# A change to a kernel

A Trainium2 kernel in raw Bass. Each change is traced through the code before it is run; then its result is given, and at the end why.

## The inputs

The reference program's inputs, by name, type and shape:

~~~text
L0_attn_hidden_states: float32 [16, 256, 128]
L0_attn_Wq: float32 [128, 128]
L0_attn_bq: float32 [128]
L0_attn_Wk: float32 [128, 128]
L0_attn_bk: float32 [128]
L0_attn_Wv: float32 [128, 128]
L0_attn_bv: float32 [128]
L0_attn_W1: float32 [128, 128]
L0_attn_b1: float32 [128]
L0_attn_W2: float32 [128, 16]
L0_attn_b2: float32 [16]
L0_ffn_router_w: float32 [32, 128]
L0_ffn_router_bias: float32 [32]
L0_ffn_gate_w: float32 [32, 128, 128]
L0_ffn_up_w: float32 [32, 128, 128]
L0_ffn_down_w: float32 [32, 128, 128]
L0_ffn_sgate_w: float32 [512, 128]
L0_ffn_sup_w: float32 [512, 128]
L0_ffn_sdown_w: float32 [128, 512]
L1_attn_ln1_g: float32 [128]
L1_attn_ln1_b: float32 [128]
L1_attn_ln2_g: float32 [128]
L1_attn_ln2_b: float32 [128]
L1_attn_time_decay: float32 [128]
L1_attn_time_first: float32 [128]
L1_attn_time_mix_k: float32 [128]
L1_attn_time_mix_v: float32 [128]
L1_attn_time_mix_r: float32 [128]
L1_attn_att_Wk: float32 [128, 128]
L1_attn_att_Wv: float32 [128, 128]
L1_attn_att_Wr: float32 [128, 128]
L1_attn_att_Wo: float32 [128, 128]
L1_attn_cm_k: float32 [128]
L1_attn_cm_r: float32 [128]
L1_attn_ffn_Wk: float32 [512, 128]
L1_attn_ffn_Wr: float32 [128, 128]
L1_attn_ffn_Wv: float32 [128, 512]
L1_ffn_shared_w1: float32 [512, 128]
L1_ffn_shared_w2: float32 [128, 512]
L1_ffn_experts_w1: float32 [8, 512, 128]
L1_ffn_experts_w2: float32 [8, 128, 512]
L1_ffn_gate_w: float32 [8, 128]
~~~

## The kernel

This version passes the check below. Parts that the changes do not touch are left out, as marked.

~~~python
import itertools
from contextlib import ExitStack
import numpy as np
import concourse.bass as bass
from concourse import mybir
F32 = mybir.dt.float32
F32R = mybir.dt.float32r
BF16 = mybir.dt.bfloat16
I32 = mybir.dt.int32
ALU = mybir.AluOpType
ACT = mybir.ActivationFunctionType
AX = mybir.AxisListType
P = 128
NB, T = 16, 256
TILES = NB * T // P
GROUPS = 8
TPG = TILES // GROUPS
GW = TPG * P
BPG = GW // T
TPB = T // P
N = TILES * P
HEADS, HD = 16, 8
HR = 32
LO, HI = 16, 16
# ... lines 25 to 29 left out
ROWS0 = -(-(K0 * TILES // 2 + E0 - 1) // TPG) * GW
ROWS1 = -(-(K1 * TILES // 2 + E1 - 1) // TPG) * GW
# ... lines 32 to 38 left out
FROM = 1
NEVER = -1e38
OUTSIDE = -3e38
def at(tile, start, size=P):
    return tile[:, bass.ds(start, size)]
def pipelined(eng, n, step):
    assert n % 2 == 0
    step(0, 0)
    with eng.Fori(0, n // 2 - 1) as i2:
# ... lines 48 to 51 left out
def is_at(i, n):
    return isinstance(i, int) and i == n
def groups(eng, group):
    group(0, True)
    with eng.Fori(1, GROUPS) as g:
# ... lines 57 to 63 left out
class Chain:
    def __init__(self, eng, sem, base=0):
        self.eng, self.sem, self.base, self.n = eng, sem, base, 0
# ... lines 67 to 69 left out
    def wait(self):
        self.eng.wait_ge(self.sem, FROM + self.base + self.n)
# ... lines 72 to 74 left out
def build(nc, a, out):
    top = ExitStack()
    with top:
        def keep(name, cols, dt=F32, rows=P):
            return top.enter_context(nc.sbuf_tensor(name, [rows, cols], dt))
# ... lines 80 to 90 left out
        def plain_semaphore(name):
# ... lines 92 to 101 left out
        x_tok = keep("x_tok", N)
        y_tok = keep("y_tok", N)
        h_tok = keep("h_tok", N)
        ident = keep("ident", P)
        ones = keep("ones", P)
        stats = keep("stats", TILES * 6)
        mean = keep("mean", TILES)
        rstd = keep("rstd", TILES)
        spread = keep("spread", TILES)
        root_tmp = keep("root_tmp", 2 * TILES)
        g_stats, g_mv = keep("g_stats", TPG * 6), keep("g_mv", TPG * 2)
        g_rstd, g_var = (keep(n, TPG) for n in ("g_rstd", "g_var"))
        scale_y1, shift_y1, shift_x1 = (keep(n, TILES) for n in ("scale_y1", "shift_y1", "shift_x1"))
        rows_of0, weight0 = keep("rows_of0", TILES * K0, I32), keep("weight0", K0 * TILES)
        ys0 = nc.dram_tensor("e0_ys1", (ROWS0, P), F32, kind="Internal").ap()
        zeros = keep("zeros", P)
        sorted_rows = [[nc.dram_tensor(f"e{layer}_xs{i}", (n, P), F32, kind="Internal").ap() for i in range(2)]
                       for layer, n in enumerate((ROWS0, ROWS1))]
        rows_cleared = [nc.alloc_semaphore(f"e{layer}_rows_cleared") for layer in range(2)]
        def row_stats(dve, src, done):
            with dve.Fori(0, GROUPS) as g:
                for t in range(TPG):
                    nc.vector.bn_stats(at(stats, g * (TPG * 6) + t * 6, 6),
                                       at(src, g * GW + t * P)).then_inc(done, 1)
            dve.wait_ge(done, FROM + TILES)
# ... lines 127 to 194 left out
        def norm_rows(dve, src, dst, done, tiles=TPG):
            with dve.Fori(0, GROUPS) as g:
                for t in range(TPG):
                    last = nc.vector.tensor_scalar(
                        at(dst, g * GW + t * P), at(src, g * GW + t * P),
                        at(mean, g * TPG + t, 1), at(rstd, g * TPG + t, 1), ALU.subtract, ALU.mult)
                last.then_inc(done, 1)
        def residual_norm(dve, c, g, y, normed):
            group_root(c, y, g_stats, g_mv, g_rstd, g_var)
            for t in range(TPG):
                cols = slice(t * P, (t + 1) * P)
# ... lines 206 to 208 left out
        def residual_add(pool, g, normed, added):
            pool.wait_ge(normed, FROM + g + 1)
            nc.gpsimd.tensor_tensor(at(x_tok, g * GW, GW), at(x_tok, g * GW, GW),
                                    at(y_tok, g * GW, GW), ALU.add).then_inc(added, 1)
        def transposes(pe, src, banks, ready, done, evacuated):
            for g in range(GROUPS):
# ... lines 215 to 217 left out
                for t in range(TPG):
                    o = (g * TPG + t) * P
                    last = nc.tensor.transpose(banks[g % 2][:, t * P:(t + 1) * P], src[:, o:o + P], ident[:, :])
                last.then_inc(done, 1)
        with ExitStack() as s:
            loaded, made = semaphore("x_loaded"), semaphore("constants_made")
            with nc.Block() as block:
# ... lines 225 to 230 left out
                def _(dve):
                    nc.vector.memset(ones[:, :], 1.0)
                    nc.vector.memset(zeros[:, :], 0.0)
                @block.gpsimd
                def _(pool):
                    nc.gpsimd.memset(ident[:, :], 0.0).then_inc(made, 1)
                    pool.wait_ge(made, FROM + 1)
                    nc.gpsimd.affine_select(out=ident[:, :], in_=ident[:, :], compare_op=ALU.not_equal,
                                            fill=1.0, base=0, pattern=[[-1, P]], channel_multiplier=1)
# ... lines 240 to 248 left out
def attention0(nc, a, env):
    x_tok, y_tok, h_tok = env["x_tok"], env["y_tok"], env["h_tok"]
    ident, ones = env["ident"], env["ones"]
    phase = ExitStack()
    with phase:
        def sb(name, cols, dt=F32, rows=P):
            return phase.enter_context(nc.sbuf_tensor(name, [rows, cols], dt))
        PR = 2 * HR
        proj = {"q": sb("proj_q", N, rows=PR), "k": sb("proj_k", N, rows=PR)}
        pstat = {w: sb(f"pstat_{w}", NB * 6, rows=PR) for w in "qk"}
        pmean = {w: sb(f"pmean_{w}", NB, rows=PR) for w in "qk"}
# ... lines 260 to 265 stand in the diff
            sem = lambda n: env["semaphore"](n)
            ps = [s.enter_context(nc.psum_tensor(f"ps{i}", [P, GW], F32)) for i in range(8)]
            w = {n: tb(f"w_{n}", P) for n in ("Wv", "W1")}
            w_qk = tb("w_qk", 2 * P)
            b_qk = tb("b_qk", 2 * P)
            w2 = tb("w2", PR)
            b = {n: tb(f"b_{n}", 1) for n in ("bv", "b1")}
            b2 = tb("b2", 1, rows=PR)
            h_fm = tb("h_fm", N)
            qk_tok = tb("qk_tok", LO * 2 * P)
            rows_fm = {"q": h_tok, "k": y_tok}
            v_fm, v_cent = tb("v_fm", GW), tb("v_cent", GW)
# ... lines 278 to 284 left out
            v_ps, v_sb = sem("v_ps"), sem("v_sb")
# ... lines 286 to 291 left out
            v_self, centred, vt_ps, vt_sb = sem("v_self"), sem("centred"), sem("vt_ps"), sem("vt_sb")
            NQ = LO // 2
            NTURN = 2 * HEADS // TPG
            up = {"q": ps[3], "k": ps[4]}
            down = {"q": ps[5], "k": ps[6]}
            with nc.Block() as block:
                @block.sync
                def _(sp):
# ... lines 300 to 308 left out
                    for r in range(2):
                        sp.dma_start(w2[:, r * HR:r * HR + HEADS], a["W2"]).then_inc(weights, 16)
                        sp.dma_start(b2[r * HR:r * HR + HEADS, :], a["b2"]).then_inc(weights, 16)
                    for rows, done in zip(env["sorted_rows"], env["rows_cleared"]):
                        for x in rows:
                            sp.dma_start(x.rearrange("(p n) c -> p n c", p=P),
                                         env["zeros"][:, :].unsqueeze(1).broadcast_to([P, x.shape[0] // P, P])).then_inc(
# ... lines 316 to 324 left out
                def _(pe):
                    env["transposes"](pe, h_tok, ps[6:8], rows_ready, fm_ps, fm_sb)
# ... lines 327 to 329 left out
                    for half in range(2):
                        if half:
                            pe.wait_ge(turned_ps, FROM + NTURN)
                        for i in range(NQ):
# ... lines 334 to 336 left out
                            for l in range(2):
                                last = nc.tensor.matmul(ps[n % 2][:, l * 2 * P:(l + 1) * 2 * P],
# ... lines 339 to 342 left out
                        for i in range(NTURN):
# ... lines 344 to 346 left out
                            for t in range(TPG):
                                o = (i * TPG + t) * P
                                last = nc.tensor.transpose(ps[2 + n % 2][:, t * P:(t + 1) * P],
                                                           qk_tok[:, o:o + P], ident[:, :])
                            last.then_inc(turned_ps, 1)
                    pe.wait_ge(turned_sb, FROM + 2 * NTURN)
                    def step(g, u):
                        if not is_at(g, GROUPS):
                            pe.wait_ge(v_sb, FROM + g)
                            nc.tensor.matmul(ps[2][:, :], w["Wv"][:, :], at(h_fm, g * GW, GW),
                                             start=True, stop=True).then_inc(v_ps, 1)
                            for x in "qk":
                                pe.wait_ge(up_sb[x], FROM + g)
                                nc.tensor.matmul(up[x][:, :], w["W1"][:, :], at(rows_fm[x], g * GW, GW),
                                                 start=True, stop=True).then_inc(up_ps[x], 1)
                        if not is_at(g, 0):
                            for x in "qk":
                                pe.wait_ge(up_sb[x], FROM + g)
                                pe.wait_ge(pr_sb[x], FROM + g - 1)
                                nc.tensor.matmul(down[x][0:PR, :], w2[:, :], gelu[x][:, :],
                                                 start=True, stop=True).then_inc(pr_ps[x], 1)
                        if not is_at(g, GROUPS):
                            pe.wait_ge(centred, FROM + g + 1)
                            pe.wait_ge(vt_sb, FROM + g)
                            for t in range(TPG):
                                last = nc.tensor.transpose(ps[7][:, t * P:(t + 1) * P],
                                                           v_cent[:, t * P:(t + 1) * P], ident[:, :])
                            last.then_inc(vt_ps, 1)
# ... lines 375 to 380 stand in the diff
                            nc.scalar.activation(at(h_fm, g2 * (2 * GW) + u * GW, GW), ps[6 + u][:, :],
                                                 ACT.Copy).then_inc(fm_sb, 1)
                    for n in range(2 * NTURN):
                        half, x, hq = n // NTURN, n % NTURN // (NTURN // 2), n % (NTURN // 2)
                        act.wait_ge(turned_ps, FROM + n + 1)
                        dst = rows_fm["qk"[x]][:, :].rearrange("p (b h t) -> p h b t", h=HEADS, t=HI)
                        nc.scalar.activation(
                            dst[:, hq * TPG:(hq + 1) * TPG, half * NB // 2:(half + 1) * NB // 2, :],
# ... lines 389 to 400 stand in the diff
                    env["norm_dve"](dve, c, x_tok, stats_done)
                    env["norm_rows"](dve, x_tok, h_tok, rows_ready)
                    dve.wait_ge(weights, FROM + WLOADS * 16)
                    for n in range(2 * NQ):
                        half, i = n // NQ, n % NQ
# ... lines 406 to 408 left out
                        nc.vector.tensor_tensor(
                            qk_tok[:, :].rearrange("p (h l d) -> p l h d", l=LO, d=HD)[:, 2 * i:2 * i + 2],
                            ps[n % 2][:, :].rearrange("p (l h d) -> p l h d", l=2, d=HD),
                            b_qk[:, :].rearrange("p (h d) -> p h d", d=HD).unsqueeze(1).broadcast_to(
                                [P, 2, 2 * HEADS, HD]), ALU.add).then_inc(qk_sb, 1)
# ... lines 414 to 422 stand in the diff
                        c.wait()
                        sv = vstat[:, :].rearrange("p (t s) -> p t s", s=6)
                        c.link(nc.vector.tensor_tensor(vmean[:, :], sv[:, :, 1], sv[:, :, 4], ALU.add))
                        c.link(nc.vector.tensor_scalar(vmean[:, :], vmean[:, :], 0.5, None, ALU.mult))
                        dve.wait_ge(vt_ps, FROM + g)
                        for i in range(BPG):
                            last = nc.vector.tensor_scalar(v_cent[:, i * T:(i + 1) * T], v_fm[:, i * T:(i + 1) * T],
# ... lines 430 to 433 left out
                        dve.sem_inc(centred, 1)
                        assert c.n == steps
                    def projections(g):
                        for x in "qk":
                            dve.wait_ge(pr_ps[x], FROM + g + 1)
                            nc.vector.tensor_scalar(at(proj[x], g * GW, GW), down[x][0:PR, :], b2[:, :], None,
                                                    ALU.add).then_inc(pr_sb[x], 1)
                        for x in "qk":
                            dve.wait_ge(pr_sb[x], FROM + g + 1)
                            for i in range(BPG):
                                nc.vector.bn_stats(at(pstat[x], g * (BPG * 6) + i * 6, 6),
                                                   at(proj[x], g * GW + i * T, T)).then_inc(pstats_done, 1)
                    def step(g, u):
                        if not is_at(g, GROUPS):
# ... lines 448 to 456 stand in the diff
            def tb(name, cols, dt=F32, rows=P):
                return s.enter_context(nc.sbuf_tensor(name, [rows, cols], dt))
# ... lines 459 to 466 stand in the diff
            hi_r = tb("hi_r", T, F32R, rows=PR)
            cols = tb("cols", HEADS * VC)
            rest = tb("rest", HEADS * VC)
            vals = [tb(f"vals{i}", TPB * HEADS * PARTS * VC, BF16) for i in range(2)]
# ... lines 471 to 474 left out
            k_neg = [tb(f"k_neg{u}", TPB * HEADS) for u in range(2)]
            sums = tb("sums", TPB * HEADS * VC)
            num = tb("num", T)
            n1, n2 = tb("n1", TPB * HEADS), tb("n2", TPB * HEADS)
# ... lines 479 to 485 stand in the diff
            q_ps_dve, q_ps_act, masks_dve, masks_act, neg_ready, masked, sums_out = map(
                sem, ("q_ps_dve", "q_ps_act", "masks_dve", "masks_act", "neg_ready", "masked", "sums_out"))
            batch_self, stats_done = sem("batch_self"), sem("stats_done")
            stats = env["stats"]
            HALF = HEADS // 2
            HV = PARTS * VC
            with nc.Block() as block:
                @block.vector
                def _(dve):
# ... lines 495 to 502 left out
                    with dve.Fori(0, NB) as b_:
                        c = Chain(dve, prep, b_ * steps)
                        dve.wait_ge(qk_ps, FROM + b_)
                        c.mark(nc.vector.tensor_scalar(qn[0:PR, :], at(proj["q"], b_ * T, T), at(pmean["q"], b_, 1),
                                                       at(rs, b_, 1), ALU.subtract, ALU.mult))
                        c.link(nc.vector.tensor_scalar(kn[0:PR, :], at(proj["k"], b_ * T, T), at(pmean["k"], b_, 1),
                                                       at(rs, b_, 1), ALU.subtract, ALU.mult))
                        dve.sem_inc(qk_rows, 1)
                        nc.vector.tensor_copy(q_parts[0:HR, bass.ds(b_ * T, T)], qn[0:HR, :])
                        c.link(nc.vector.tensor_copy(hi_r[HR:PR, :], qn[HR:PR, :]))
                        c.link(nc.vector.tensor_tensor(q_parts[HR:PR, bass.ds(b_ * T, T)], qn[HR:PR, :],
                                                       hi_r[HR:PR, :].bitcast(F32), ALU.subtract))
                        assert c.n == steps
                    steps = 11
                    def masks(b_, parity):
                        for quad in range(QS // 2):
                            dve.wait_ge(q_ps_dve, FROM + b_ * (QS // 2) + quad + 1)
                            for j in range(TPB):
                                keys = k_tok[:, bass.ds(b_ * (TPB * HEADS) + j * HEADS + quad * HQ, HQ)]
                                last = nc.vector.tensor_tensor(
                                    mask[parity][quad][j][:, :].rearrange("p (h t) -> p h t", t=T),
                                    psq[0][:, :].rearrange("p (h t) -> p h t", t=T),
                                    keys.unsqueeze(2).broadcast_to([P, HQ, T]), ALU.is_ge)
                            last.then_inc(masks_dve, 1)
                    def results(b_):
# ... lines 528 to 539 left out
                        q = at(q_tok, b_ * (TPB * HEADS), TPB * HEADS)
                        q_b = q.unsqueeze(2).broadcast_to([P, TPB * HEADS, HD])
# ... lines 542 to 546 left out
                        ks = at(k_sum, b_ * HEADS, HEADS).unsqueeze(1).broadcast_to([P, TPB, HEADS])
# ... lines 548 to 554 left out
                        c.link(nc.vector.tensor_tensor(at(y_tok, b_ * T, T).rearrange("p (h r) -> p h r", r=HD), num3,
                                                       n1[:, :].unsqueeze(2).broadcast_to([P, TPB * HEADS, HD]), ALU.mult))
                        assert c.n == steps, c.n
                        for t in range(TPB):
                            nc.vector.bn_stats(at(stats, b_ * (TPB * 6) + t * 6, 6),
                                               at(y_tok, b_ * T + t * P)).then_inc(stats_done, 1)
                    def step(b_, parity):
                        if not is_at(b_, NB):
                            masks(b_, parity)
                        if not is_at(b_, 0):
                            results(b_ - 1)
                    pipelined(dve, NB, step)
                    dve.wait_ge(stats_done, FROM + TILES)
                @block.scalar
                def _(act):
                    with act.Fori(0, NB) as b_:
                        act.wait_ge(qk_ps, FROM + b_ + 1)
                        for x, dst in enumerate((q_tok, k_tok)):
                            last = nc.scalar.activation(
                                at(dst, b_ * (TPB * HEADS), TPB * HEADS).rearrange("p (u h) -> p u h", h=HEADS),
                                pso[0][:, x * TPB * P:(x + 1) * TPB * P].rearrange(
                                    "p (u h) -> p u h", h=P)[:, :, 0:HEADS], ACT.Copy)
                        last.then_inc(qk_sb, 1)
                        act.wait_ge(ksum_ps, FROM + b_ + 1)
                        nc.scalar.activation(at(k_sum, b_ * HEADS, HEADS), pso[1][:, 0:HEADS],
                                             ACT.Copy).then_inc(ksum_sb, 1)
                    with act.Fori(0, NB // 2) as b2_:
                        for u in range(2):
                            act.wait_ge(q_ps_act, FROM + b2_ * QS + u * (QS // 2) + 1)
                            nc.scalar.activation(k_neg[u][:, :], at(k_tok, b2_ * (2 * TPB * HEADS) + u * TPB * HEADS,
                                                                    TPB * HEADS),
                                                 ACT.Copy, scale=-1.0).then_inc(neg_ready, 1)
                            for j in range(TPB):
# ... lines 588 to 590 left out
                                def signs(keys):
                                    for h in range(HQ):
                                        head = (QS // 2 + j) * HQ + h
                                        last = nc.scalar.activation(
                                            mask[u][QS // 2 + j][keys][:, h * T:(h + 1) * T],
                                            psq[1][:, h * T:(h + 1) * T], ACT.Sign,
                                            bias=k_neg[u][:, keys * HEADS + head:keys * HEADS + head + 1])
                                    return last
                                act.wait_ge(cols_ready, FROM + tile + 1)
                                nc.scalar.activation(part[:, :, 0, :], cols[:, :].rearrange(
                                    "p (h r) -> p h r", r=VC), ACT.Copy).then_inc(hi_ready, 1)
# ... lines 602 to 606 left out
                                act.wait_ge(rest_ready, FROM + tile + 1)
                                nc.scalar.activation(part[:, :, 1, :], rest[:, :].rearrange(
                                    "p (h r) -> p h r", r=VC), ACT.Copy).then_inc(mid_ready, 1)
                                signs(1).then_inc(masks_act, 1)
                @block.gpsimd
# ... lines 612 to 631 stand in the diff
                    with pool.Fori(0, NB // 2) as b2_:
                        for u in range(2):
                            for j in range(TPB):
                                tile = b2_ * (2 * TPB) + u * TPB + j
                                part = vals[u][:, j * HEADS * HV:(j + 1) * HEADS * HV].rearrange(
# ... lines 637 to 639 left out
                                v3 = at(v_tok, tile * P, P).rearrange("p (h r) -> p h r", r=HD)
                                k2 = at(k_tok, tile * HEADS, HEADS)
                                nc.gpsimd.tensor_copy(c3[:, :, 0:HD], v3)
                                nc.gpsimd.tensor_tensor(c3[:, :, HD:2 * HD], v3,
                                                        k2.unsqueeze(2).broadcast_to([P, HEADS, HD]), ALU.mult)
# ... lines 645 to 647 left out
                                pool.wait_ge(mid_ready, FROM + tile)
                                nc.gpsimd.tensor_tensor(r3, c3, part[:, :, 0, :], ALU.subtract).then_inc(rest_ready, 1)
                                pool.wait_ge(mid_ready, FROM + tile + 1)
                                ins = nc.gpsimd.tensor_tensor(part[:, :, 2, :], r3, part[:, :, 1, :], ALU.subtract)
# ... lines 652 to 658 stand in the diff
                        for x, src in enumerate((qn, kn)):
                            for t in range(TPB):
                                o = (x * TPB + t) * P
                                last = nc.tensor.transpose(pso[0][:, o:o + P], src[:, t * P:(t + 1) * P],
                                                           ident[:, :])
                        last.then_inc(qk_ps, 1)
                        pe.wait_ge(qk_sb, FROM + b_ + 1)
                        pe.wait_ge(ksum_sb, FROM + b_)
                        for t in range(TPB):
                            last = nc.tensor.matmul(pso[1][:, 0:HEADS], ones[:, :],
                                                    at(k_tok, b_ * (TPB * HEADS) + t * HEADS, HEADS),
# ... lines 670 to 676 stand in the diff
                        done, read = (q_ps_dve, masks_dve) if on_dve else (q_ps_act, masks_act)
                        nth = quad % (QS // 2)
                        pe.wait_ge(read, FROM + b_ * (QS // 2) + nth)
                        for h in range(HQ):
                            last = nc.tensor.matmul(psq[0 if on_dve else 1][:, h * T:(h + 1) * T],
                                                    pick[:, (quad * HQ + h) * P:(quad * HQ + h + 1) * P],
                                                    q_parts[:, bass.ds(b_ * T, T)], start=True, stop=True)
# ... lines 684 to 710 left out
                    def step(b_, parity):
                        now, before = not is_at(b_, NB), not is_at(b_, 0)
# ... lines 713 to 730 left out
def routed(nc, a, env, layer):
    x_tok, y_tok, h_tok, ident = (env[n] for n in ("x_tok", "y_tok", "h_tok", "ident"))
    stats, mean, rstd, spread = (env[n] for n in ("stats", "mean", "rstd", "spread"))
    gated = layer == 0
    E, K, SH, WE = ((E0, K0, SH0, WE0), (E1, K1, CH1, WE1))[layer]
    pre = f"e{layer}_"
    LW = E + 8
    NP, PT, GPP = 2, TILES // 2, GROUPS // 2
    PE_COLS = PT * E
# ... lines 740 to 747 left out
    xs, cleared = env["sorted_rows"][layer], env["rows_cleared"][layer]
# ... lines 749 to 754 left out
    with ExitStack() as s:
        def tb(name, cols, dt=F32, rows=P):
            return s.enter_context(nc.sbuf_tensor(pre + name, [rows, cols], dt))
        def bank(name, n=1):
            return s.enter_context(nc.psum_tensor(pre + "ps_" + name, [P, n * GW], F32))
        sem = lambda n: env["semaphore"](pre + n)
        plain = lambda n: env["plain_semaphore"](pre + n)
# ... lines 762 to 766 left out
        router, bias = tb("router", E), tb("bias", E) if gated else None
        if gated:
            scale_y, shift_y, shift_x = tb("scale_y", TILES), tb("shift_y", TILES), tb("shift_x", TILES)
# ... lines 770 to 777 left out
        count, padded, ends, base = (tb(n, E) for n in ("count", "padded", "ends", "base"))
        upto = tb("upto", PE_COLS)
        tile_start, below, owner = tb("tile_start", 1), tb("below", E), tb("owner", 1)
        gates, places = tb("gates", TILES * E), tb("places", TILES * E)
        place8 = tb("place8", TILES * 8)
        rows_of = env["rows_of0"] if gated else tb("rows_of", TILES * K, I32)
        tile_cols = tb("tile_cols", NP * JT, I32, rows=1)
        pick, weight = tb("pick", PE_COLS), env["weight0"] if gated else tb("weight", K * TILES)
# ... lines 786 to 792 left out
        with ExitStack() as lent:
            def early(name, dt=F32):
                return [lent.enter_context(nc.sbuf_tensor(f"{pre}{name}{g}", [P, GW], dt)) for g in range(OWN, GROUPS)]
# ... lines 796 to 801 left out
        B = best[:, :].rearrange("p (t e) -> p t e", e=8)
        C = chosen[:, :].rearrange("p (t e) -> p t e", e=8)
        M = mask[:, :].rearrange("p (t e) -> p t e", e=E)
        G = gates[:, :].rearrange("p (t e) -> p t e", e=E)
        PL = places[:, :].rearrange("p (t e) -> p t e", e=E)
# ... lines 807 to 840 left out
        with nc.Block() as block:
            @block.sync
            def _(sp):
                sp.dma_start(router[:, :], a["router" if gated else "gate_w1"]).then_inc(small, 16)
                if gated:
                    sp.dma_start(bias[:, :], a["router_bias"].partition_broadcast(P)).then_inc(small, 16)
# ... lines 847 to 885 left out
            def _(pool):
# ... lines 887 to 892 left out
                nc.gpsimd.iota(tile_start[:, 0:1], pattern=[[P * P, 1]], base=0, channel_multiplier=P,
                               allow_small_or_imprecise_dtypes=True).then_inc(constants, 1)
                pool.wait_ge(constants, FROM + 6)
                nc.gpsimd.affine_select(out=later[:, :], in_=later[:, :], compare_op=ALU.is_ge, fill=0.0, base=0,
                                        pattern=[[-1, P]], channel_multiplier=1).then_inc(constants, 1)
# ... lines 898 to 930 left out
            def _(pe):
                def turn(g):
# ... lines 933 to 935 left out
                    for t in range(TPG):
                        last = nc.tensor.transpose(ps_t[:, t * P:(t + 1) * P], tile(h_tok, g * TPG + t), ident[:, :])
# ... lines 938 to 959 left out
                def owners(part):
                    pe.wait_ge(owner_ready, FROM + part + 1)
                    nc.tensor.matmul(ps_l[0:1, 0:P], owner[:, :], ident[:, :], start=True, stop=True).then_inc(owner_ps, 1)
                def products(dst, name, o, g):
                    wh, wl = w_hi[name][:, o:o + P], w_lo[name][:, o:o + P]
                    nc.tensor.matmul(dst, wl, h_hi[g][:, :], start=True, stop=False)
                    nc.tensor.matmul(dst, wh, h_lo[g][:, :], start=False, stop=False)
                    return nc.tensor.matmul(dst, wh, h_hi[g][:, :], start=False, stop=True)
# ... lines 968 to 1032 left out
                def turn_x(q):
                    pe.wait_ge(loaded[q % XB], FROM + 16 * (q // XB + 1))
                    pe.wait_ge(x_sb, FROM + max(q - len(ps_x) + 1, 0))
                    for t in range(TPG):
                        o = slice(t * P, (t + 1) * P)
                        last = nc.tensor.transpose(ps_x[q % len(ps_x)][:, o], x_rows[q % XB][:, o], ident[:, :])
                    last.then_inc(x_ps, 1)
                def gate_up(n):
# ... lines 1041 to 1043 left out
                    for t in range(TPG):
                        col = pe.snap(cols[n % 2][t], min_val=0, max_val=top)
                        last = nc.tensor.matmul(ps_gu[n % 2][:, t * 2 * P:(t + 1) * 2 * P],
                                                x_turned[n % 2][:, t * P:(t + 1) * P], at(w_all, col, 2 * P),
                                                start=True, stop=True)
                    last.then_inc(first_ps, 1)
                def turn_h(n):
                    pe.wait_ge(t_hidden, FROM + n + 1)
                    pe.wait_ge(h_sb, FROM + n)
                    for t in range(TPG):
                        o = slice(t * P, (t + 1) * P)
                        last = nc.tensor.transpose(ps_h[:, o], hidden[n % 2][:, o], ident[:, :])
                    last.then_inc(h_ps, 1)
                def down(n):
                    pe.wait_ge(h_sb, FROM + n + 1)
                    pe.wait_ge(y_sb, FROM + n)
                    for t in range(TPG):
                        o = slice(t * P, (t + 1) * P)
                        col = pe.snap(cols[n % 2][t], min_val=0, max_val=top)
                        last = nc.tensor.matmul(ps_y[:, o], h_turned[n % 2][:, o], at(w_all, col + 2 * P, P),
                                                start=True, stop=True)
                    last.then_inc(y_ps, 1)
                def up_wide(n):
# ... lines 1067 to 1072 left out
                    nc.tensor.matmul(ps_up[n % 2][:, :], x_turned[q % 2][:, t * P:(t + 1) * P], at(w_all, col, CH1 * P),
                                     start=True, stop=True).then_inc(first_ps, 1)
                def turn_wide(n):
                    pe.wait_ge(t_hidden, FROM + n + 1)
                    pe.wait_ge(h_sb, FROM + max(n - 1, 0))
                    for i in range(CH1):
                        o = slice(i * P, (i + 1) * P)
                        last = nc.tensor.transpose(ps_hh[n % 2][:, o], hidden[n % 2][:, o], ident[:, :])
                    last.then_inc(h_ps, 1)
                def down_wide(n):
# ... lines 1083 to 1086 left out
                    for i in range(CH1):
                        col = pe.snap(cols[q % 2][t], min_val=0, max_val=top)
                        last = nc.tensor.matmul(ps_yy[q % 2][:, t * P:(t + 1) * P], h_turned[n % 2][:, i * P:(i + 1) * P],
                                                at(w_all, col + (CH1 + i) * P, P), start=(i == 0), stop=(i == CH1 - 1),
# ... lines 1091 to 1121 left out
            def _(act):
                def norm_y(g):
                    act.wait_ge(y_scaled, FROM + 1)
                    for t in range(g * TPG, (g + 1) * TPG):
                        last = nc.scalar.activation(tile(y_tok, t), tile(y_tok, t), ACT.Identity,
                                                    bias=shift_y[:, t:t + 1], scale=scale_y[:, t:t + 1])
                    last.then_inc(y_normed, 1)
                def norm_x(g):
                    if g // 2 >= SCALED:
                        act.wait_ge(x_scaled, FROM + g // 2 + 1 - SCALED)
                    for t in range(g * TPG, (g + 1) * TPG):
                        last = nc.scalar.activation(tile(h_tok, t), tile(x_tok, t), ACT.Identity,
                                                    bias=shift_x[:, t:t + 1], scale=rstd[:, t:t + 1])
                    last.then_inc(h_ready, 1)
                def turned(g):
                    act.wait_ge(fm_ps, FROM + g + 1)
                    nc.scalar.activation(h_fm[g][:, :], ps_t[:, :], ACT.Copy).then_inc(fm_sb, 1)
                def high(g):
                    act.wait_ge(fm_sb, FROM + g + 1)
                    nc.scalar.activation(h_hi[g][:, :], h_fm[g][:, :], ACT.Copy).then_inc(hi_sb, 1)
                def exps(part):
                    act.wait_ge(shifted, FROM + part + 1)
                    dst = G[:, part * PT:(part + 1) * PT]
                    nc.scalar.activation(dst, dst, ACT.Exp).then_inc(exped, 1)
# ... lines 1146 to 1201 left out
                def x_out(q):
                    act.wait_ge(x_ps, FROM + q + 1)
                    act.wait_ge(first_ps, FROM + max(q - 1, 0) * (1 if gated else TPG))
                    nc.scalar.activation(x_turned[q % 2][:, :], ps_x[q % len(ps_x)][:, :], ACT.Copy).then_inc(x_sb, 1)
# ... lines 1206 to 1215 left out
                def h_out(n):
                    act.wait_ge(h_ps, FROM + n + 1)
                    act.wait_ge(y_ps, FROM + max(n - 1, 0))
                    nc.scalar.activation(h_turned[n % 2][:, :], (ps_h if gated else ps_hh[n % 2])[:, :],
                                         ACT.Copy).then_inc(h_sb, 1)
# ... lines 1221 to 1232 left out
            def _(dve):
# ... lines 1234 to 1271 left out
                def choose(part):
# ... lines 1273 to 1281 left out
                    first = B[:, :, 0:1].broadcast_to([P, PT, E])
                    nc.vector.tensor_tensor(g, L[:, :, 0:E], first, ALU.subtract).then_inc(shifted, 1)
# ... lines 1284 to 1425 left out
                def combine(t):
# ... lines 1427 to 1436 left out
                    first = g % GPP == 0
# ... lines 1438 to 1483 left out
def rwkv(nc, a, env):
    x_tok, y_tok, h_tok, ident = env["x_tok"], env["y_tok"], env["h_tok"], env["ident"]
# ... lines 1486 to 1490 left out
    with ExitStack() as s:
        def tb(name, cols, dt=F32, rows=P):
            return s.enter_context(nc.sbuf_tensor("c_" + name, [rows, cols], dt))
        def pair(name, cols):
            return [tb(f"{name}{i}", cols) for i in range(2)]
        def bank(name):
            return s.enter_context(nc.psum_tensor("c_ps_" + name, [P, GW], F32))
        def b3(x, n=T):
            return x.rearrange("p (b t) -> p b t", t=n)
        sem = lambda n: env["semaphore"]("c_" + n)
# ... lines 1501 to 1524 left out
        GPP, PT, GB = GROUPS // 2, TILES // 2, 2 * TPG
# ... lines 1526 to 1530 left out
        gathered = [env["plain_semaphore"](f"c_gathered{i}") for i in range(GB)]
# ... lines 1532 to 1541 left out
        f_ps, f_sb, squared, v_ps, prod_ready, y_out, stats_done = map(
            sem, ("f_ps", "f_sb", "squared", "v_ps", "prod_ready", "y_out", "stats_done"))
# ... lines 1544 to 1555 left out
        with nc.Block() as block:
# ... lines 1557 to 1562 left out
            def _(dve):
# ... lines 1564 to 1675 left out
                def product(g):
                    dve.wait_ge(v_ps, FROM + g + 1)
# ... lines 1678 to 1778 left out
                dve.wait_ge(stats_done, FROM + TILES)
                dve.wait_ge(front_ready, FROM + 2)
            @block.scalar
            def _(act):
                nc.scalar.activation(decay[:, :], vec["time_decay"][:, :], ACT.Exp).then_inc(derived, 1)
                def rows_in(g):
                    act.wait_ge(scaled1, FROM + (1 if g < GPP else (g - GPP) // 2 + 2))
                    for t in range(TPG):
                        last = nc.scalar.activation(tile(y_tok, g, t), tile(x_tok, g, t), ACT.Identity,
                                                    bias=col(shift1, g, t), scale=col(scale1, g, t))
                    last.then_inc(rows1, 1)
                    for t in range(TPG):
                        last = nc.scalar.activation(tile(h_tok, g, t), tile(x_tok, g, t), ACT.Identity,
                                                    bias=col(shift0, g, t), scale=col(rstd, g, t))
# ... lines 1793 to 1800 left out
                def turned_in(g):
                    act.wait_ge(fm1_ps, FROM + g + 1)
                    act.wait_ge(kvr_ps, FROM + 3 * max(g - 1, 0))
                    nc.scalar.activation(b3(xa[g % 2][:, :], W1T)[:, :, 1:W1T], b3(ps_t[0][:, :]), ACT.Identity,
                                         bias=vec["ln1_b"][:, :], scale=vec["ln1_g"][:, :]).then_inc(xa_ready, 1)
# ... lines 1806 to 1812 left out
                def feed(g):
                    act.wait_ge(v_ps, FROM + g)
# ... lines 1815 to 1834 left out
                def rows_mid(g):
                    act.wait_ge(scaled2, FROM + g + 1)
                    for t in range(TPG):
                        last = nc.scalar.activation(tile(y_tok, g, t), tile(h_tok, g, t), ACT.Identity,
                                                    bias=shift2[:, t:t + 1], scale=g_rstd[:, t:t + 1])
                    last.then_inc(rows2, 1)
                def turned_mid(g):
                    act.wait_ge(fm2_ps, FROM + g + 1)
                    act.wait_ge(f_mixed, FROM + 2 * max(g - 1, 0))
                    nc.scalar.activation(b3(xc[g % 2][:, :], W1T)[:, :, 1:W1T], b3(ps_t[1][:, :]), ACT.Identity,
                                         bias=vec["ln2_b"][:, :], scale=vec["ln2_g"][:, :]).then_inc(xc_ready, 1)
                def front_norm_y(g):
                    act.wait_ge(front_scaled, FROM + 1)
                    for t in range(TPG):
                        last = nc.scalar.activation(tile(y_tok, g, t), tile(y_tok, g, t), ACT.Identity,
                                                    bias=col(shift_y1, g, t), scale=col(scale_y1, g, t))
                    last.then_inc(front_normed, 1)
                def front_norm_x(g):
                    act.wait_ge(front_ready, FROM + g // 2 + 1)
                    for t in range(TPG):
                        last = nc.scalar.activation(tile(h_tok, g, t), tile(x_tok, g, t), ACT.Identity,
                                                    bias=col(shift_x1, g, t), scale=col(x_rstd, g, t))
                    last.then_inc(front_rows, 1)
                def tail_normed(j):
                    g = GPP + j
                    act.wait_ge(t_scaled, FROM + j + 1)
                    for t in range(TPG):
                        last = nc.scalar.activation(tile(y_tok, g, t), tile(y_tok, g, t), ACT.Identity,
                                                    bias=t_shift[:, t:t + 1], scale=t_rstd[:, t:t + 1])
# ... lines 1864 to 1903 left out
            def _(pe):
# ... lines 1905 to 1940 left out
                def feed_out(g):
# ... lines 1942 to 1949 left out
                    last.then_inc(v_ps, 1)
# ... lines 1951 to 1968 left out
def laid_out(d):
# ... lines 1970 to 1992 left out
    first = f("L1_ffn_experts_w1").transpose(2, 0, 1)
# ... lines 1994 to 2006 left out
~~~

## The check

Each version is built for the chip and then run in the instruction-level simulator with its race detector on. The run must end, and the outputs must be finite and agree with the reference within bounds. A version can fail by a data race, a semaphore race, a deadlock, NaN or inf, wrong values, a read of memory that it has not written, or a refusal by the build. The simulator fills memory that was never written with NaN and refuses most reads of bytes that still belong to an earlier tile.

## Change 1, to the kernel above

~~~diff
--- before.py
+++ after.py
@@ -260,6 +260,9 @@
         pvar = {w: sb(f"pvar_{w}", NB, rows=PR) for w in "qk"}
         ptmp = sb("ptmp", NB, rows=PR)
         v_tok = sb("v_tok", N)
+        q_parts = sb("q_parts", N, F32R)
+        pick = sb("pick", HEADS * P, F32R)
+        pick_made, rows_cleared = env["plain_semaphore"]("pick_made"), env["plain_semaphore"]("rows_cleared")
         with ExitStack() as s:
             def tb(name, cols, dt=F32, rows=P):
                 return s.enter_context(nc.sbuf_tensor(name, [rows, cols], dt))
@@ -375,6 +378,13 @@
                     pipelined(pe, GROUPS, step)
                 @block.scalar
                 def _(act):
+                    for rows, first in ((slice(0, HR), 0), (slice(HR, PR), HR), (slice(PR, P), 0)):
+                        nc.scalar.activation(pick[rows, :].rearrange("p (h t) -> p h t", t=P),
+                                             ident[rows, first:first + HEADS].unsqueeze(2).broadcast_to(
+                                                 [rows.stop - rows.start, HEADS, P]), ACT.Copy).then_inc(pick_made, 1)
+                    nc.scalar.activation(q_parts[PR:P, :].rearrange("p (t c) -> p t c", c=P),
+                                         env["zeros"][PR:P, :].unsqueeze(1).broadcast_to([P - PR, TILES, P]),
+                                         ACT.Copy).then_inc(rows_cleared, 1)
                     with act.Fori(0, GROUPS // 2) as g2:
                         for u in range(2):
                             act.wait_ge(fm_ps, FROM + g2 * 2 + u + 1)
@@ -389,12 +399,19 @@
                             ps[2 + n % 2][:, :].rearrange("p (h b t) -> p h b t", h=TPG, t=HI),
                             ACT.Copy).then_inc(turned_sb, 1)
                     act.wait_ge(weights, FROM + WLOADS * 16)
-                    with act.Fori(0, GROUPS) as g:
+                    for g in range(GROUPS):
+                        act.wait_ge(v_ps, FROM + g + 1)
+                        if g:
+                            act.wait_ge(centred, FROM + g)
+                        nc.scalar.activation(v_fm[:, :], ps[2][:, :], ACT.Identity,
+                                             bias=b["bv"][:, :]).then_inc(v_sb, 1)
                         for x in "qk":
                             act.wait_ge(up_ps[x], FROM + g + 1)
                             act.wait_ge(pr_ps[x], FROM + g)
                             nc.scalar.activation(gelu[x][:, :], up[x][:, :], ACT.Gelu,
                                                  bias=b["b1"][:, :]).then_inc(up_sb[x], 1)
+                        act.wait_ge(vt_ps, FROM + g + 1)
+                        nc.scalar.activation(v_tok[:, g * GW:(g + 1) * GW], ps[7][:, :], ACT.Copy).then_inc(vt_sb, 1)
                 @block.vector
                 def _(dve):
                     c = Chain(dve, self_done)
@@ -414,9 +431,6 @@
                     steps = 2 + 2 * BPG
                     def centre(g):
                         c = Chain(dve, v_self, g * steps)
-                        dve.wait_ge(v_ps, FROM + g + 1)
-                        nc.vector.tensor_scalar(v_fm[:, :], ps[2][:, :], b["bv"][:, :], None,
-                                                ALU.add).then_inc(v_sb, 1)
                         dve.wait_ge(v_sb, FROM + g + 1)
                         for i in range(BPG):
                             c.mark(nc.vector.bn_stats(vstat[:, i * 6:i * 6 + 6], v_fm[:, i * T:(i + 1) * T]))
@@ -448,9 +462,6 @@
                             centre(g)
                         if not is_at(g, 0):
                             projections(g - 1)
-                        if not is_at(g, GROUPS):
-                            dve.wait_ge(vt_ps, FROM + g + 1)
-                            nc.vector.tensor_copy(at(v_tok, g * GW, GW), ps[7][:, :]).then_inc(vt_sb, 1)
                     pipelined(dve, GROUPS, step)
                     dve.wait_ge(pstats_done, FROM + GROUPS * 2 * BPG)
         with ExitStack() as s:
@@ -459,8 +470,6 @@
             sem = lambda n: env["semaphore"](n)
             psq = [s.enter_context(nc.psum_tensor(f"ps_q{i}", [P, HQ * T], F32)) for i in range(2)]
             pso = [s.enter_context(nc.psum_tensor(f"ps_o{i}", [P, GW], F32)) for i in range(2 * TPB)]
-            q_parts = tb("q_parts", N, F32R)
-            pick = tb("pick", HEADS * P, F32R)
             q_tok, k_tok = tb("q_tok", TILES * HEADS), tb("k_tok", TILES * HEADS)
             k_sum = tb("k_sum", NB * HEADS)
             qn, kn = tb("qn", T), tb("kn", T)
@@ -479,7 +488,6 @@
             self_done = sem("dve_done")
             prep, qk_rows, qk_ps, qk_sb = sem("prep"), sem("qk_rows"), sem("qk_ps"), sem("qk_sb")
             ksum_ps, ksum_sb = sem("ksum_ps"), sem("ksum_sb")
-            pick_made, rows_cleared = sem("pick_made"), sem("rows_cleared")
             cols_self, cols_ready, hi_ready, mid_ready, rest_ready = map(
                 sem, ("cols_self", "cols_ready", "hi_ready", "mid_ready", "rest_ready"))
             vals_ready = sem("vals_ready")
@@ -612,20 +620,11 @@
                 def _(pool):
                     nc.gpsimd.memset(qn[PR:P, :], 0.0).then_inc(rows_cleared, 1)
                     nc.gpsimd.memset(kn[PR:P, :], 0.0).then_inc(rows_cleared, 1)
-                    nc.gpsimd.memset(q_parts[PR:P, :].bitcast(F32), 0.0).then_inc(rows_cleared, 1)
-                    pool.wait_ge(rows_cleared, FROM + 3)
-                    nc.gpsimd.memset(pick[:, :].bitcast(F32), 0.0).then_inc(pick_made, 1)
-                    pool.wait_ge(pick_made, FROM + 1)
-                    for r in range(2):
-                        dst = pick[r * HR:r * HR + HR, :].rearrange("p (h t) -> p h t", t=P)
-                        nc.gpsimd.affine_select(out=dst, in_=pick[r * HR:r * HR + HR, :].bitcast(F32).rearrange(
-                            "p (h t) -> p h t", t=P), compare_op=ALU.not_equal, fill=1.0, base=0,
-                            pattern=[[-1, HEADS], [0, P]], channel_multiplier=1).then_inc(pick_made, 1)
-                    pool.wait_ge(pick_made, FROM + 3)
+                    pool.wait_ge(rows_cleared, 3)
                     nc.gpsimd.memset(ones_bf[:, :], 1.0).then_inc(pick_made, 1)
                     nc.gpsimd.memset(head_weight[:, 0:HALF], 1.0).then_inc(pick_made, 1)
                     nc.gpsimd.memset(head_weight[:, HALF:HEADS], 0.5).then_inc(pick_made, 1)
-                    pool.wait_ge(pick_made, FROM + 6)
+                    pool.wait_ge(pick_made, 6)
                     c3 = cols[:, :].rearrange("p (h r) -> p h r", r=VC)
                     nc.gpsimd.tensor_copy(c3[:, :, 2 * HD], head_weight[:, :])
                     r3 = rest[:, :].rearrange("p (h r) -> p h r", r=VC)
@@ -652,7 +651,7 @@
                             ins.then_inc(vals_ready, 1)
                 @block.tensor
                 def _(pe):
-                    pe.wait_ge(rows_cleared, FROM + 3)
+                    pe.wait_ge(rows_cleared, 3)
                     with pe.Fori(0, NB) as b_:
                         pe.wait_ge(qk_rows, FROM + b_ + 1)
                         pe.wait_ge(qk_sb, FROM + b_)
@@ -670,7 +669,7 @@
                                                     start=(t == 0), stop=(t == TPB - 1))
                         last.then_inc(ksum_ps, 1)
                     pe.wait_ge(ksum_sb, FROM + NB)
-                    pe.wait_ge(pick_made, FROM + 6)
+                    pe.wait_ge(pick_made, 6)
                     pe.wait_ge(prep, FROM + NB * 4)
                     def spread_q(b_, quad):
                         on_dve = quad < QS // 2
~~~

### Trace

1. The hunks, in order.
 - Hunk 1: `q_parts` (F32R, N columns), `pick` (F32R, HEADS * P columns) and semaphores `pick_made`, `rows_cleared` are made at phase level, the last two through `env["plain_semaphore"]`.
 - Hunk 2: ACT, at the start of the first block, fills `pick` in three row slices and zeroes `q_parts[PR:P]`.
 - Hunk 3: the ACT loop becomes a Python loop. It gains the `v_fm` evacuation of ps[2] and the `v_tok` evacuation of ps[7].
 - Hunks 4 and 5: DVE loses those two evacuations.
 - Hunks 6 and 7: the old tensors and semaphores go.
 - Hunk 8: Pool loses the memsets and selects of `pick` and `q_parts`; its waits become 3 and 6.
 - Hunks 9 and 10: the PE waits become 3 and 6.

2. Space. N = 4096, so `q_parts` takes 16384 bytes per partition and `pick` 2048 * 4 = 8192. They are new only to the first inner scope, growth of 24 KiB. Printed residents there: x_tok, y_tok, h_tok 48 KiB; ident, ones, zeros 1.5; proj 32; v_tok 16; q_parts and pick 24; h_fm 16; qk_tok 16*256*4 = 16; v_fm, v_cent 4; weights about 3.3; two gelu tiles 4. That gives about 165 KiB plus small statistics, against roughly 208 usable by the Trainium skill's SBUF page. Some allocations are left out, but the printed sum leaves about 40 KiB. The second scope holds the same tensors as before.

3. Contents of `pick`. Previously the value was 1 where p_local - h == 0, in each of the two 32-row slices, else 0. Now rows 0..31 read `ident[p, 0:16]`: row 0 has 1 at h=0, row 15 at h=15, rows 16..31 are zero. Rows 32..63 read `ident[p, 32:48]`: row 32 gives h=0, row 47 gives h=15. Rows 64..127 read columns 0..15, all zero. Identical, and 0 and 1 survive conversion to F32R. The slices start at 0, 32 and 64 and the views are [rows, 16, 128] on both sides.

4. `q_parts[64:128]` is viewed as 32 tiles of 128; the source is `zeros[64:128]` broadcast over 32. 32 * 128 = 4096, so every column is covered. Rows 0..31 and 32..63 are still written per batch by DVE `tensor_copy` and `tensor_tensor`, under the same name. Both ACT outputs are SBUF, of F32R type, which the matmul consumes directly.

5. Are `ident` and `zeros` ready when ACT reads them? `zeros` is memset by DVE in the constants block, `ident` by Pool there. The attention block follows that block, and SP already reads `zeros` in it without a semaphore of its own. The end of the earlier block separates them. Other users of both in this block only read.

6. Counts of the plain semaphores. Do 3 and 6 fit? `rows_cleared`: ACT adds 1, Pool adds 1 for `qn` and 1 for `kn`: 3. `pick_made`: the ACT loop adds 3, Pool adds 1 for ones_bf and 2 for head_weight: 6. The helper's body is left out; the dropped `FROM` agrees with a start at zero. Each wait demands every increment there is, so no subset from another engine can satisfy it. Old intermediate waits such as `pick_made` at `FROM + 1` vanished together with the instructions they guarded.

7. ps[2] and `v_fm`, g=0. PE waits `v_sb` at 1 (FROM + 0), multiplies, `v_ps` becomes 2. ACT waits 2, writes `v_fm`, `v_sb` becomes 2. DVE `centre(0)` waits `v_sb` 2, then bn_stats. At g=1 PE waits `v_sb` 2, meaning ACT has finished reading ps[2], then overwrites it. ACT waits `v_ps` 3 and `centred` 2 before rewriting `v_fm`. Does `centred` cover the DVE reads? It is raised after the v_cent instructions, the last readers; lines 430 to 433 are left out, yet the PE read of `v_cent` depends on the same completions. At g=7 the wait is `centred` 8, raised by `centre(6)`.

8. ps[7] and `v_cent`, `v_tok`. PE transposes for g wait `centred` FROM+g+1 and `vt_sb` FROM+g. ACT waits `vt_ps` FROM+g+1, copies ps[7] to `v_tok` columns g*512..g*512+511, and increments `vt_sb`. PE cannot rewrite ps[7] before that. DVE writes the next `v_cent` only after `dve.wait_ge(vt_ps, FROM + g)`, still present in `centre`. So removing the DVE wait on `vt_ps` takes nothing from `v_cent`.

9. Can the three queues now block each other? At g=3: PE v matmul needs `v_sb` 4 from ACT trip 2; up needs `up_sb` 4 from trip 2; down(2) needs `up_sb` 4 and `pr_sb` 3, the latter from projections(1) in DVE step 2. ACT trip 3 takes `v_ps` 5 and `centred` 4, then releases `centre(3)`. Gelu needs `up_ps` 5 and `pr_ps` 4; down(2) supplies the latter without needing ACT trip 3. PE then needs `centred` 5, for which DVE `centre(3)` needs `v_sb` 5 and `vt_ps` 4, both available. Transposes run, `vt_ps` 5, ACT completes. DVE projections(2) needs `pr_ps` 4, also met.

10. Edges. At g=0 ACT skips `centred`, and `pr_ps` at 1 holds from the start. At PE step 8 only down(7) runs: `up_sb` 9 from ACT trip 7, `pr_sb` 8 from projections(6) in DVE step 7. DVE step 8 does projections(7). ACT ends with `vt_ps` 9, raised in PE step 7. The chain closes.

11. PSUM sharing. ps[2] and ps[3] were read by ACT as turned banks; PE waits `turned_sb` at FROM + 2*NTURN before its first v matmul. ps[6] and ps[7] served h transposes that ACT evacuated earlier on its own queue and signalled. In steady state ACT reads 2, 3, 4, 7 and DVE reads 5, 6, each guarded by its own pair.

12. Operands. `activation(..., ACT.Identity, bias=b["bv"])` adds a [P,1] bias, the same value as the removed add; ACT has waited `weights`. ScalarE may read PSUM by the Trainium skill's PSUM page. DVE `steps = 2 + 2 * BPG` is unaffected, since the removed add used `v_sb`, not `v_self`.

13. The final `v_tok` copy has no later wait in its block, and Pool reads it in the next. The block boundary separates them, the same separation the constants rely on; `q_parts` and `pick` cross it too, with counts waited as well.

14. Weighing. No fault emerges. The riskiest new access is the ACT rewrite of `v_fm` against DVE's reads, closed by `act.wait_ge(centred, FROM + g)`. Residual doubt lies in the unprinted semaphore helper. The forecast is that this version passes.

Verdict before the run: it passes the check (chance of passing: 90 in 100).

### Result

The version passed the check.

## Why change 1 passed

A near version failed with a data race:

~~~text
RaceCondition: Serialization hazard (Pool instruction with Q7 core 0 writing SBUF partitions 64-79 then Pool instruction with Q7 core 4 writing SBUF partitions 64-79): the earlier instruction is Pool instruction #13 and engine Pool is only synchronized with Pool instructions through #11 when the current instruction issues; two Q7 cores both reading, or both writing, the same 16 SBUF partitions at the same time can corrupt data and hang the Pool engine (seen on trn2 hardware). Make the Pool engine wait for the earlier instruction's completion before it issues the current one.
Earlier instruction:
[cut]
~~~

From that version to this one:

~~~diff
--- before.py
+++ after.py
@@ -621,4 +621,5 @@
                     nc.gpsimd.memset(qn[PR:P, :], 0.0).then_inc(rows_cleared, 1)
                     nc.gpsimd.memset(kn[PR:P, :], 0.0).then_inc(rows_cleared, 1)
+                    pool.wait_ge(rows_cleared, 3)
                     nc.gpsimd.memset(ones_bf[:, :], 1.0).then_inc(pick_made, 1)
                     nc.gpsimd.memset(head_weight[:, 0:HALF], 1.0).then_inc(pick_made, 1)
~~~

The easiest break is in the Pool queue, where the change removes two memsets and the loop of two selects. What remains is `nc.gpsimd.memset(qn[PR:P, :], 0.0)` and the same for `kn`, then `nc.gpsimd.memset(ones_bf[:, :], 1.0)`. The first two start at partition 64, so Q7 core 0 writes partitions 64-79. The third starts at 0, so core 4 writes them. The tensors differ, yet the message's rule forbids two cores both writing the same 16 partitions at once. The Trainium skill's GPSIMD page adds that consecutive Pool instructions are no barrier between the cores.

The line that keeps it right is `pool.wait_ge(rows_cleared, 3)`. The semaphore receives one increment from ACT's `q_parts` activation and two from the Pool memsets, so 3 proves both memsets complete. The near version lacks only this line. Its message names core 0, then core 4, on partitions 64-79, with earlier instruction #13 and synchronization only through #11. The pair is likely the `kn` memset and the `ones_bf` memset. Before the change, `pool.wait_ge(rows_cleared, FROM + 3)` did this work.

The two evacuations moved to ACT hold through `v_ps`, `v_sb`, `centred`, `vt_ps` and `vt_sb`.

The trace in hindsight. The forecast was right. Steps 7 to 10 decide the moved ACT evacuations, and their semaphore values recount correctly. Step 6 counts `rows_cleared` to 3 and `pick_made` to 6 correctly, but treats the Pool wait only as a count. It never asks what the wait orders on Pool itself: the start-64 memsets against the start-0 memset. Step 14 therefore names `v_fm` as the riskiest access and misses the one the near version broke.

Step 6 inferred the start at zero from the dropped `FROM`, with the `plain_semaphore` helper left out, and step 7 leaned on left-out lines before `dve.sem_inc(centred, 1)`. The result settles both only for this simulator run; a chip run is not run.

To carry over. When Pool instructions are removed or moved, check each remaining neighbouring pair whose operands start at different partitions, even in different tensors, for a completion wait between them, since different Q7 cores may write the same 16 partitions.
